# A change to a kernel

A Trainium2 kernel in raw Bass. Each change is traced through the code before it is run; then its result is given, and at the end why.

## The inputs

From the reference program:

~~~python
kernel_name = 'mk_recurrent_d2_jaxref_r8_3e0e69'
~~~

The reference program's inputs, by name, type and shape:

~~~text
L0_attn_x: float32 [8, 512, 128]
L0_attn_Wq: float32 [128, 128]
L0_attn_bq: float32 [128]
L0_attn_Wk: float32 [128, 128]
L0_attn_bk: float32 [128]
L0_attn_Wv: float32 [128, 128]
L0_attn_bv: float32 [128]
L0_attn_Wo: float32 [128, 128]
L0_attn_bo: float32 [128]
L0_ffn_ln_w: float32 [128]
L0_ffn_ln_b: float32 [128]
L0_ffn_router_w: float32 [128, 8]
L0_ffn_gate_w: float32 [8, 128, 256]
L0_ffn_up_w: float32 [8, 128, 256]
L0_ffn_down_w: float32 [8, 256, 128]
L0_ffn_sh_gate: float32 [128, 256]
L0_ffn_sh_up: float32 [128, 256]
L0_ffn_sh_down: float32 [256, 128]
L1_attn_W_in: float32 [128, 256]
L1_attn_conv_w: float32 [256, 1, 4]
L1_attn_conv_b: float32 [256]
L1_attn_W_x: float32 [256, 40]
L1_attn_W_dt: float32 [8, 256]
L1_attn_b_dt: float32 [256]
L1_attn_A_log: float32 [256, 16]
L1_attn_D: float32 [256]
L1_attn_W_out: float32 [256, 128]
L1_ffn_w_gate: int32 [384, 128]
L1_ffn_w_up: int32 [384, 128]
L1_ffn_w_down: int32 [128, 384]
~~~

## The kernel

This version passes the check below. Parts that the changes do not touch are left out, as marked.

~~~python
import concourse.bass as bass
from concourse import mybir
from contextlib import ExitStack
def attention_moe_mamba_ffn(nc, t, out):
    fp32 = mybir.dt.float32
    i32 = mybir.dt.int32
    u32 = mybir.dt.uint32
    ALU = mybir.AluOpType
    ACT = mybir.ActivationFunctionType
    X = mybir.AxisListType.X
    ds = bass.ds
    P = 128
    NB, L, D = t["x"].shape
    TPB = L // P
    NT = NB * TPB
    NE = t["router"].shape[1]
    I = t["gate"].shape[2]
    KI = I // P
    SLOT_TILES = NT + NE
    LN_EPS = 1e-5
    DI = t["W_in"].shape[1]
    KH = DI // P
# ... lines 23 to 26 left out
    HID = t["wg"].shape[1]
    KF = HID // P
# ... lines 29 to 31 left out
    with ctx:
        def sb(name, shape, dt=fp32):
            return ctx.enter_context(nc.sbuf_tensor(name, shape, dt))
        def sem(name):
            return ctx.enter_context(nc.semaphore(name))
# ... lines 37 to 41 left out
        x_all = sb("x_all", [P, NT, D])
# ... lines 43 to 48 left out
        attn_all = sb("attn_all", [P, NT, D])
        const = sb("const", [P, t["const"].shape[1]])
        psum = ctx.enter_context(nc.psum_tensor("psum", [P, 8, 512], fp32))
        stats = sb("stats", [P, NT, 6])
# ... lines 53 to 57 left out
        W_dt = sb("W_dt", [P, DI])
        b_dt = sb("b_dt", [P, KH])
        A = sb("A", [P, KH, NS])
# ... lines 61 to 63 left out
        wgu = sb("wgu", [P, 2 * HID])
        wd = sb("wd", [P, KF, D])
        wi = nf_all[:, :, :].rearrange("p j d -> p (j d)")[:, 0:3 * HID].bitcast(i32)
        xn1T_all = vo_all[:, :, :].rearrange("p j d -> p (j d)")
# ... lines 68 to 89 left out
        bank = [psum[:, i, :] for i in range(8)]
# ... lines 91 to 104 left out
        def mean_var(dve, link, mean, var, tmp, st):
            me, mo = st[:, :, 1], st[:, :, 4]
            link(nc.vector.tensor_tensor(mean, me, mo, ALU.add))
            link(nc.vector.tensor_scalar(mean, mean, 0.5, None, ALU.mult))
            link(nc.vector.tensor_tensor(tmp, me, mo, ALU.subtract))
            link(nc.vector.tensor_tensor(tmp, tmp, tmp, ALU.mult))
            link(nc.vector.tensor_tensor(var, st[:, :, 2], st[:, :, 5], ALU.add))
            link(nc.vector.tensor_scalar(var, var, 1.0 / D, None, ALU.mult))
            link(nc.vector.scalar_tensor_tensor(var, tmp, 0.25, var, ALU.mult, ALU.add))
        with ExitStack() as ph:
# ... lines 115 to 119 left out
            std = sb1("std", [P, 2, NT])
# ... lines 121 to 253 left out
            def _(act):
# ... lines 255 to 265 left out
                def turned_z(b):
                    act.wait_ge(S["zT_ps"], b + 1)
                    nc.scalar.activation(nfT_all[:, b * L:(b + 1) * L], bank[bZ[b % 2]], ACT.Identity,
                                         bias=cols[:, 3:4], scale=cols[:, 2:3]).then_inc(S["nfT"], 1)
                def half_scores(b):
                    act.wait_ge(S["top"], b + 1)
                    nc.scalar.activation(half[:, b * TPB:(b + 1) * TPB], top[:, b * TPB:(b + 1) * TPB], ACT.Tanh,
                                         scale=0.5).then_inc(S["half"], 1)
                def scaled(b):
                    act.wait_ge(S["score"], b + 1)
                    act.wait_ge(S["nf_ps"], b + 1)
                    for i in tiles(b):
                        ins = nc.scalar.activation(nf_rows[:, i, 0:D], bank[bN[b % 2]][:, cols4(i)], ACT.Copy,
                                                   scale=score[:, i:i + 1])
# ... lines 280 to 300 left out
            def _(dve):
                n = [0]
                def link(ins):
                    n[0] += 1
                    ins.then_inc(s_dve, 1)
                    dve.wait_ge(s_dve, n[0])
                def norms(b):
                    dve.wait_ge(s_rs, 1)
                    for i in tiles(b):
                        ins = nc.vector.tensor_scalar(res_all[:, i, :], x_all[:, i, :], mean_r[:, i:i + 1],
                                                      rstd1[:, i:i + 1], ALU.subtract, ALU.mult)
                    ins.then_inc(S["xn"], 1)
# ... lines 313 to 338 left out
                me, mo = stats[:, :, 1], stats[:, :, 4]
# ... lines 340 to 416 left out
        with ExitStack() as ph:
# ... lines 418 to 440 left out
            def at(b, n, c):
                return (b + 1) * names[n] + c
# ... lines 443 to 446 left out
            xT = over[:, 512:512 + 2 * P].rearrange("p (u s) -> p u s", s=P)
# ... lines 448 to 461 left out
            def _(sp):
# ... lines 463 to 480 left out
                for dst, src in [(wi[:, 0:HID], t["wg"]), (wi[:, HID:2 * HID], t["wu"]),
                                 (wi[:, 2 * HID:3 * HID].rearrange("p (k d) -> p k d", d=D),
                                  t["wd"].rearrange("(k p) d -> p k d", p=P))]:
                    sp.dma_start(dst, src).then_inc(s_lw, 16)
                for u in range(SLOT_TILES - XN):
                    sp.wait_ge(E["xT_ps"], u + 1)
                    sp.wait_ge(s_out[u % UN], 16 * (u // UN + 1))
                    sp.dma_start(xs_t[:, u % XN, :], slots(xs_dram, u + XN)).then_inc(s_in[u % XN], 16)
# ... lines 489 to 505 left out
            def _(pe):
# ... lines 507 to 528 left out
                def round_(b, more):
                    def w(n, c):
                        pe.wait_ge(S[n], at(b, n, c))
                    def turn(j):
                        w("p", j + 1)
                        w("pT_sb", j + 1 - 2)
                        for c in range(TPB):
                            ins = nc.tensor.transpose(bank[2 + j % 2][:, c * P:(c + 1) * P],
                                                      PR[:, j % 2, c * P:(c + 1) * P], ident)
                        ins.then_inc(S["pT_ps"], 1)
# ... lines 539 to 583 left out
                def turn_x(u):
                    pe.wait_ge(s_in[u % XN], 16 * (u // XN + 1))
                    if u >= 2:
                        pe.wait_ge(E["xT"], u - 1)
                    else:
                        pe.wait_ge(S["u"], at(NB - 1, "u", TPB - 1 + u))
                    nc.tensor.transpose(bank[u % 2][:, 0:P], xs_t[:, u % XN, 0:D], ident).then_inc(E["xT_ps"], 1)
# ... lines 591 to 593 left out
                def up(u):
                    pe.wait_ge(E["xT"], u + 1)
# ... lines 596 to 644 left out
            def _(act):
                def keys(b):
                    act.wait_ge(S["k_ps"], at(b, "k_ps", 1))
                    act.wait_ge(S["s_ps"], at(b, "s_ps", 0))
                    nc.scalar.activation(k_w[:, :], bank[6], ACT.Identity, bias=cols[:, 1:2]).then_inc(S["k_sb"], 1)
                def tanhs(b, j):
                    act.wait_ge(S["s_ps"], at(b, "s_ps", j + 1))
                    act.wait_ge(S["u"], at(b, "u", j + 1 - 2))
                    nc.scalar.activation(T2[:, j % 2, :], bank[j % 2], ACT.Tanh, scale=0.5).then_inc(S["t2"], 1)
                    act.wait_ge(S["w"], at(b, "w", j + 1 - 2))
                    nc.scalar.activation(T1[:, j % 2, :], bank[j % 2], ACT.Tanh).then_inc(S["t1"], 1)
                def shared(b, k):
                    act.wait_ge(S["shg_ps"], at(b, "shg_ps", k + 1))
                    act.wait_ge(S["sha"], at(b, "sha", k))
                    nc.scalar.activation(sht[:, :], bank[5], ACT.Tanh, scale=0.5).then_inc(S["sht"], 1)
                def round_(b, more):
                    def w(n, c):
                        act.wait_ge(S[n], at(b, n, c))
                    def probs(j):
# ... lines 664 to 667 left out
                        nc.scalar.activation(PR[:, j % 2, :], W[:, j % 2, :], ACT.Exp, bias=nbias[:, j:j + 1],
                                             scale=0.1, accum_out=rsum[:, j:j + 1]).then_inc(S["p"], 1)
                    def turned(j):
                        w("pT_ps", j + 1)
                        w("o_ps", j + 1 - 2)
                        nc.scalar.activation(PT[:, j % 2, :, :], bank[2 + j % 2].rearrange("p (c s) -> p c s", s=P),
                                             ACT.Copy).then_inc(S["pT_sb"], 1)
# ... lines 675 to 700 left out
                def x_out(u):
                    act.wait_ge(E["xT_ps"], u + 1)
                    if u >= 2:
                        act.wait_ge(E["gu_ps"], u - 1)
                    nc.scalar.activation(xT[:, u % 2, :], bank[u % 2][:, 0:P], ACT.Copy).then_inc(E["xT"], 1)
# ... lines 706 to 729 left out
            def _(dve):
# ... lines 731 to 744 left out
                def round_(b, first, more):
                    def w(n, c):
                        dve.wait_ge(S[n], at(b, n, c))
# ... lines 748 to 774 left out
                    def residual():
                        w("shd_ps", 1)
                        nc.vector.tensor_tensor(res_all[:, ds(b * TPB, TPB), :], res_all[:, ds(b * TPB, TPB), :],
                                                bank[7].rearrange("p (j d) -> p j d", d=D), ALU.add).then_inc(S["res"], 1)
# ... lines 779 to 844 left out
        with ExitStack() as ph:
            def sb6(name, shape, dt=fp32):
                return ph.enter_context(nc.sbuf_tensor(name, shape, dt))
            NP = NS // 2
            R = 4
            RA = 2
# ... lines 851 to 860 left out
            dA = psum[:, 0:2 * RA, :].rearrange("p (r n) l -> p r n l", n=2)
            tc_ = sb6("tconv", [P, KH, L])
            xv = sb6("xv", [P, KH, L])
            tf = sb6("tf", [P, L])
            fa = sb6("fa", [P, L])
            hff = sb6("hff", [P, KF, L])
            ssmT = sb6("ssmT", [P, L])
            Cc = sb6("Cc", [P, 2, TPB, NS])
            tg = sb6("tg", [P, L])
            G1 = sb6("G1", [P, 2, L])
            ab = sb6("ab", [P, KH, L])
            rl = sb6("rl", [P, KH, L])
            lg = sb6("lg", [P, KH, L])
            e1 = sb6("e1", [P, KH, L])
            delta = sb6("delta", [P, 2, KH, L])
            du = sb6("du", [P, 2, KH, L])
            acc = sb6("acc", [P, 2, TPB, D])
            skip_sb = sb6("skip_sb", [P, 2, TPB, D])
# ... lines 879 to 885 stand in the diff
            std1 = sb6("std1", [P, NT])
            rs1 = sb6("rs1", [P, NT])
            over = xnT_all[:, :]
# ... lines 889 to 896 stand in the diff
            s_o = sem("p6_out_stored")
            names = {"xv_ps": KH, "yh": KH, "tc": KH, "xv": KH, "ff_ps": KF, "tf": KF, "fa": KF, "hf": KF,
                     "ssm_ps": 1, "ssm": 1, "C_ps": 1, "C": 1, "dn_ps": 1, "tg": 1, "G1": 1, "dt_ps": KH, "rl": KH,
                     "ey": 1, "lg": 1, "e1": 1, "corr": 1, "sp": 1, "delta": 1, "du": 1, "acc_ps": 1, "acc0": 1, "t": 1,
                     "ts": len(ON_ACT), "accP": len(ON_ACT),
                     "dA": 2 * NP, "dbx": 2 * NP, "scan": 2 * NP, "G": NS, "acc": len(ON_DVE) * TPB, "os": 1, "og": 1, "ow": 1}
            S = {n: sem("p6_" + n) for n in names}
            def at(b, n, c):
                return (b + 2) * names[n] + c
            bM, Gb = (4, 5), (6, 7)
# ... lines 907 to 925 left out
            def _(sp):
                def round_(b, p, scan, prep, ahead, end):
                    if prep:
                        sp.wait_ge(S["ssm"], at(b + 1, "ssm", 1))
# ... lines 930 to 932 left out
                    if end:
                        sp.wait_ge(S["ow"], at(b - 1, "ow", 1))
# ... lines 935 to 937 left out
                    if prep:
                        sp.wait_ge(s_bst, (b + 3) * 16)
                        alone(sp)
                        for q in range(NP):
                            if not scan and q == NP // 2:
                                sp.wait_ge(F["sg"], NB)
                            sp.wait_ge(S["dbx"], at(b, "dbx", 2 * q + 2))
                            alone(sp)
                            sp.dma_start(B_pair(q), bt_dram[ds(b + 1, 1), 2 * q:2 * q + 2, :].to_broadcast([P, 2, L]))\
                                .then_inc(s_bld[q], 16)
                rounds(sp, round_)
                sp.wait_ge(s_o, 16 * (NB + 1))
            @block.gpsimd
            def _(pool):
# ... lines 952 to 955 left out
                for b in range(NB):
                    if b >= 2:
                        pool.wait_ge(s_moe[b % 2], 16 * (b // 2))
# ... lines 959 to 964 stand in the diff
                    def sum_scaled(c, i):
                        pool.wait_ge(S["ts"], at(c, "ts", i + 1))
                        pool.wait_ge(S["accP"], at(c, "accP", i if i > 1 else 0))
                        if i == 1:
                            pool.wait_ge(S["og"], at(c - 1, "og", 1))
                        nc.gpsimd.tensor_tensor(accP[:, :, :], ts[:, 0, :, :] if i == 1 else accP[:, :, :],
                                                ts[:, i, :, :], ALU.add).then_inc(S["accP"], 2 if i == 1 else 1)
                    def output():
# ... lines 973 to 978 left out
                        pool.wait_ge(S["G1"], at(b - 1, "G1", 1))
                        nc.gpsimd.tensor_tensor(ow[:, :, :], ow[:, :, :],
                                                G1[:, 1 - p, :].rearrange("p (j d) -> p j d", d=D),
                                                ALU.mult).then_inc(S["og"], 1)
                        pool.wait_ge(S["og"], at(b - 1, "og", 1))
                        nc.gpsimd.tensor_tensor(ow[:, :, :], ow[:, :, :], x_all[:, ds((b - 1) * TPB, TPB), :], ALU.add)\
                            .then_inc(S["ow"], 1)
                    def softplus_high():
                        w("lg", 1)
                        w("rl", KH)
                        w("delta", 0)
                        alone(pool)
                        nc.gpsimd.tensor_tensor(lg[:, :, :], lg[:, :, :], rl[:, :, :], ALU.add).then_inc(S["sp"], 1)
                    def softplus_low():
                        w("e1", 1)
                        nc.gpsimd.tensor_tensor(e1[:, :, :], ab[:, :, :], e1[:, :, :], ALU.add)\
                            .then_inc(S["corr"], 1)
                    def deltas():
                        w("sp", 1)
                        w("corr", 1)
                        pool.wait_ge(S["dA"], at(b, "dA", 0))
                        pool.wait_ge(S["du"], at(b, "du", 0))
                        nc.gpsimd.tensor_tensor(delta[:, 1 - p, :, :], e1[:, :, :], lg[:, :, :], ALU.add)\
                            .then_inc(S["delta"], 1)
                    def drives():
                        w("delta", 1)
                        w("xv", KH)
                        pool.wait_ge(S["dbx"], at(b, "dbx", 0))
                        nc.gpsimd.tensor_tensor(du[:, 1 - p, :, :], delta[:, 1 - p, :, :], xv[:, :, :], ALU.mult)\
                            .then_inc(S["du"], 1)
                    if scan:
                        pool.wait_ge(S["du"], at(b, "du", 1))
                        for q in range(NP):
# ... lines 1012 to 1016 left out
                            if q == 5 and prep:
                                softplus_high()
                            if q == 6 and prep:
                                softplus_low()
                            if q == 7:
                                if prep:
                                    deltas()
                                sum_scaled(b, 1)
                            pool.wait_ge(s_bld[q], (b + 1) * 16)
                            for h in range(KH):
                                i = 2 * q + h
                                pool.wait_ge(S["scan"], at(b, "scan", i + 1 - R))
                                nc.gpsimd.tensor_tensor(dbx[:, i % R, :, :], B_pair(q),
                                                        du[:, p, h:h + 1, :].to_broadcast([P, 2, L]), ALU.mult)\
# ... lines 1031 to 1041 stand in the diff
                        output()
                rounds(pool, round_)
            @block.tensor
            def _(pe):
                def mm(o, l, r, start=True, stop=True):
# ... lines 1047 to 1060 stand in the diff
                        if not scan:
                            return
                        q = n // 2
                        pe.wait_ge(S["scan"], at(b, "scan", 2 * q + 2))
                        drained(pe, b, n - 2)
                        for j in range(TPB):
                            for h in range(KH):
                                ins = mm(bank[Gb[n % 2]][:, j * P:(j + 1) * P],
                                         hring[:, (2 * q + h) % R, n % 2, j * P:(j + 1) * P], W_out[:, h, :],
# ... lines 1070 to 1079 stand in the diff
                        for h in range(KH):
                            ins = mm(bank[bM[0]][0:RX, :], W_x[:, h, :], xv[:, h, :], h == 0, h == KH - 1)
# ... lines 1082 to 1127 stand in the diff
                        first_preparation()
                        return
                    for q in range(NP):
                        if q:
                            project(2 * q - 2)
                            project(2 * q - 1)
                        if prep:
                            if q == 0:
                                ssm()
                                skip()
                            elif q == 1:
# ... lines 1139 to 1145 stand in the diff
                        if q >= 6 and ahead:
                            x_in(b + 2, q - 6)
                    project(NS - 2)
                    project(NS - 1)
                def turn(i):
                    pe.wait_ge(F["xn"], i + 1)
                    if i >= 2:
                        pe.wait_ge(F["xT"], i - 1)
                    for j in range(TPB):
                        ins = nc.tensor.transpose(bank[Gb[i % 2]][:, j * P:(j + 1) * P], xn1[:, i % 4, j, :], ident)
                    ins.then_inc(F["xT_ps"], 1)
                pe.wait_ge(s_set, 1)
                turn(0)
                pe.wait_ge(F["xT"], 1)
                x_in(0, 0)
                x_in(0, 1)
# ... lines 1162 to 1168 stand in the diff
                    for h in range(KH):
                        i = 2 * q + h
                        act.wait_ge(S["scan"], at(b, "scan", i + 1 - RA))
                        for k in range(2):
                            ins = nc.scalar.activation(dA[:, i % RA, k, 1:L], delta[:, p, h, 1:L], ACT.Exp,
                                                       scale=A[:, h, 2 * q + k:2 * q + k + 1])
                        ins.then_inc(S["dA"], 1)
                def gates(i):
                    act.wait_ge(s_moe[i % 2], 16 * (i // 2 + 1))
                    if i >= 2:
                        act.wait_ge(F["sg"], i - 1)
                    nc.scalar.activation(g_w[:, i % 2, :], res_all[:, i * TPB:(i + 1) * TPB, :]
                                         .rearrange("p j d -> p (j d)"), ACT.Silu).then_inc(F["si"], 1)
                def roots(g):
                    act.wait_ge(F["var"], g + 1)
                    c = slice(GROUPS[g][0] * TPB, (GROUPS[g][-1] + 1) * TPB)
                    nc.scalar.activation(std1[:, c], var1[:, c], ACT.Sqrt).then_inc(F["std"], 1)
                def turned(i):
                    act.wait_ge(F["xT_ps"], i + 1)
                    nc.scalar.activation(xn1T_all[:, i * L:(i + 1) * L], bank[Gb[i % 2]], ACT.Copy).then_inc(F["xT"], 1)
                def conv_silu(c, h):
                    act.wait_ge(S["xv_ps"], at(c, "xv_ps", h + 1))
                    act.wait_ge(S["xv"], at(c, "xv", h + 1 - KH))
                    nc.scalar.activation(tc_[:, h, :], bank[bM[h]], ACT.Tanh, bias=convb[:, h:h + 1])\
                        .then_inc(S["tc"], 1)
                    act.wait_ge(S["tc"], at(c, "tc", h + 1))
                    nc.scalar.activation(bank[bM[h]], bank[bM[h]], ACT.Identity, bias=convb[:, h:h + 1])\
                        .then_inc(S["yh"], 1)
                def scale_state(c, p, i):
                    n = ON_ACT[i]
                    act.wait_ge(S["G"], at(c, "G", n + 1))
                    act.wait_ge(S["C"], at(c, "C", 1))
                    act.wait_ge(S["accP"], at(c, "accP", max(i, 1) + 1 - len(ON_ACT)))
                    for j in range(TPB):
                        ins = nc.scalar.activation(ts[:, i, j, :], bank[Gb[n % 2]][:, j * P:(j + 1) * P], ACT.Copy,
# ... lines 1204 to 1214 stand in the diff
                        w("dt_ps", 0)
                        act.wait_ge(s_bst, (b + 2) * 16)
                        nc.scalar.activation(ssmT[0:RX, :], bank[bM[0]][0:RX, :], ACT.Copy).then_inc(S["ssm"], 1)
                    def C_out():
                        w("C_ps", 1)
# ... lines 1220 to 1226 stand in the diff
                        w("dt_ps", h + 1)
# ... lines 1228 to 1235 stand in the diff
                        nc.scalar.activation(ab[:, :, :], ab[:, :, :], ACT.Exp, scale=-1.0).then_inc(S["ey"], 1)
                    def ln_one_plus():
                        w("ey", 1)
                        w("delta", 0)
                        nc.scalar.activation(lg[:, :, :], ab[:, :, :], ACT.Ln, bias=1.0).then_inc(S["lg"], 1)
                    def one_plus():
                        w("ey", 1)
                        w("delta", 0)
                        nc.scalar.activation(e1[:, :, :], ab[:, :, :], ACT.Identity, bias=1.0).then_inc(S["t"], 1)
                    def one_minus():
                        w("t", 1)
                        nc.scalar.activation(e1[:, :, :], e1[:, :, :], ACT.Identity, bias=1.0, scale=-1.0)\
                            .then_inc(S["e1"], 1)
# ... lines 1249 to 1286 stand in the diff
                    for q in range(NP):
                        if scan and q + 1 < NP:
                            decays(b, p, q + 1)
                        if q == 0 and end:
# ... lines 1291 to 1296 stand in the diff
                            ssm_out()
                            skip_out()
                        elif q == 1:
                            C_out()
                            abs_relu(0)
# ... lines 1302 to 1317 stand in the diff
                            decays(b + 1, 1 - p, 0)
                            if ahead:
                                conv_silu(b + 2, 1)
                gates(0)
                roots(0)
                gates(1)
# ... lines 1324 to 1351 stand in the diff
                linked = [0]
                def link(ins):
                    linked[0] += 1
                    ins.then_inc(F["mv"], 1)
                    dve.wait_ge(F["mv"], linked[0])
                def moments(g):
                    c = slice(GROUPS[g][0] * TPB, (GROUPS[g][-1] + 1) * TPB)
                    dve.wait_ge(F["bn"], GROUPS[g][-1] + 1)
                    mean_var(dve, link, mean1[:, c], var1[:, c], tmp1[:, c], stats[:, c, :])
                    nc.vector.tensor_scalar(var1[:, c], var1[:, c], LN_EPS, None, ALU.add).then_inc(F["var"], 1)
                def norms(g):
                    c = slice(GROUPS[g][0] * TPB, (GROUPS[g][-1] + 1) * TPB)
                    dve.wait_ge(F["std"], g + 1)
                    nc.vector.reciprocal(rs1[:, c], std1[:, c]).then_inc(F["rs"], 1)
                    dve.wait_ge(F["rs"], g + 1)
                    for i in GROUPS[g]:
                        if i >= 4:
                            dve.wait_ge(F["xT_ps"], i - 3)
                        for j in range(TPB):
                            k = i * TPB + j
                            ins = nc.vector.tensor_scalar(xn1[:, i % 4, j, :], x_all[:, k, :], mean1[:, k:k + 1],
                                                          rs1[:, k:k + 1], ALU.subtract, ALU.mult)
                        ins.then_inc(F["xn"], 1)
                def round_(b, p, scan, prep, ahead, end):
                    def w(n, c):
                        dve.wait_ge(S[n], at(b + 1, n, c))
                    def ws(n, c):
                        dve.wait_ge(S[n], at(b, n, c))
                    def scans(q):
                        if not scan:
                            return
                        for h in range(KH):
# ... lines 1384 to 1386 left out
                            ws("G", 2 * (q + 1 - 2))
                            nc.vector.tensor_tensor_scan(hring[:, i % R, :, :].rearrange("p n l -> p (n l)"),
                                                         dA[:, i % RA, :, :].rearrange("p n l -> p (n l)"),
                                                         dbx[:, i % R, :, :].rearrange("p n l -> p (n l)"),
                                                         0.0, ALU.mult, ALU.add).then_inc(S["scan"], 1)
                    def add_state(b, p, m):
                        dve.wait_ge(S["G"], at(b, "G", m + 1))
                        if m == 0:
                            dve.wait_ge(S["acc0"], at(b, "acc0", 1))
                            dve.wait_ge(S["C"], at(b, "C", 1))
                            dve.wait_ge(S["os"], at(b - 2, "os", 1))
                        i = ON_DVE.index(m)
                        for j in range(TPB):
                            if i:
                                dve.wait_ge(S["acc"], at(b, "acc", (i - 1) * TPB + j + 1))
                            nc.vector.scalar_tensor_tensor(acc[:, p, j, :], bank[Gb[m % 2]][:, j * P:(j + 1) * P],
# ... lines 1403 to 1452 stand in the diff
                                        add_state(b - 1, 1 - p, m)
                        elif scan:
# ... lines 1455 to 1469 stand in the diff
           "gate": "L0_ffn_gate_w", "up": "L0_ffn_up_w", "down": "L0_ffn_down_w", "sh_gate": "L0_ffn_sh_gate",
           "sh_up": "L0_ffn_sh_up", "sh_down": "L0_ffn_sh_down", "W_in": "L1_attn_W_in", "conv_b": "L1_attn_conv_b",
           "W_x": "L1_attn_W_x", "W_dt": "L1_attn_W_dt", "b_dt": "L1_attn_b_dt", "A_log": "L1_attn_A_log",
# ... lines 1473 to 1499 left out
~~~

## The check

Each version is built for the chip and then run in the instruction-level simulator with its race detector on. The run must end, and the outputs must be finite and agree with the reference within bounds. A version can fail by a data race, a semaphore race, a deadlock, NaN or inf, wrong values, a read of memory that it has not written, or a refusal by the build. The simulator fills memory that was never written with NaN and refuses most reads of bytes that still belong to an earlier tile.

## Change 1, to the kernel above

~~~diff
--- before.py
+++ after.py
@@ -879,7 +879,7 @@
             ts = sb6("ts", [P, len(ON_ACT), TPB, D])
             accP = sb6("accP", [P, TPB, D])
             ow = sb6("ow", [P, TPB, D])
-            GROUPS = ((0,), (1, 2, 3), (4, 5, 6, 7))
+            GROUPS = ((0,), (1, 2), (3, 4, 5, 6, 7))
             mean1 = sb6("mean1", [P, NT])
             var1 = sb6("var1", [P, NT])
             tmp1 = sb6("tmp1", [P, NT])
@@ -889,8 +889,9 @@
             g_w = over[:, 4 * L:6 * L].rearrange("p (r l) -> p r l", l=L)
             sg = over[:, 6 * L:8 * L].rearrange("p (r l) -> p r l", l=L)
             xn1 = ts
-            F = {n: sem("p5_" + n) for n in ("si", "sg", "x1", "bn", "mv", "var", "std", "rs", "xn", "xT_ps", "xT")}
+            F = {n: sem("p5_" + n) for n in ("col", "si", "sg", "x1", "bn", "mv", "var", "std", "rs", "xn", "xT_ps", "xT")}
             s_moe = [sem(f"p5_gathered_{i}") for i in range(2)]
+            s_xd = sem("p5_residual_added")
             s_set = sem("p6_zeros_set")
             s_bst = sem("p6_B_stored")
             s_bld = [sem(f"p6_B_loaded_{q}") for q in range(NP)]
@@ -959,6 +960,11 @@
                     pool.dma_start(res_all[:, b * TPB:(b + 1) * TPB, :],
                                    moe_dram[b * L:(b + 1) * L, :].rearrange("(j p) d -> p j d", p=P),
                                    accum_op=ALU.add).then_inc(s_moe[b % 2], 16)
+                for b in range(1, NB):
+                    pool.wait_ge(F["sg"], b + 1)
+                    pool.dma_start(x_all[:, b * TPB:(b + 1) * TPB, :],
+                                   sg[:, b % 2, :].rearrange("p (j d) -> p j d", d=D), accum_op=ALU.add)\
+                        .then_inc(s_xd, 16)
                 def round_(b, p, scan, prep, ahead, end):
                     def w(n, c):
                         pool.wait_ge(S[n], at(b + 1, n, c))
@@ -1031,11 +1037,6 @@
                                     .then_inc(S["dbx"], 1)
                         if prep:
                             drives()
-                    elif prep:
-                        softplus_high()
-                        softplus_low()
-                        deltas()
-                        drives()
                     elif end:
                         sum_scaled(b - 1, 2)
                         sum_scaled(b - 1, 3)
@@ -1047,14 +1048,15 @@
                     return nc.tensor.matmul(o, l, r, start=start, stop=stop)
                 def x_in(c, h):
                     if h == 0:
-                        pe.wait_ge(S["hf"], at(c, "hf", 0))
+                        pe.wait_ge(S["hf"], at(c - 1, "hf", 0))
                     else:
-                        pe.wait_ge(S["G1"], at(c, "G1", 0))
+                        pe.wait_ge(S["G1"], at(c - 1, "G1", 0))
                     for d in range(TAPS):
                         ins = mm(bank[bM[h]][:, d:L], W_taps[:, TAPS - 1 - d, h * P:(h + 1) * P],
                                  xn1T_all[:, ds(c * L, L - d)], d == 0, d == TAPS - 1)
                     ins.then_inc(S["xv_ps"], 1)
                 def round_(b, p, scan, prep, ahead, end):
+                    bS, bC, bD = (bM[1], bM[1], bM) if scan else (0, 1, (2, 3))
                     def w(n, c):
                         pe.wait_ge(S[n], at(b + 1, n, c))
                     def project(n):
@@ -1070,10 +1072,13 @@
                                          h == 0, h == KH - 1)
                         ins.then_inc(S["G"], 1)
                     def ffn_up(k):
-                        w("rl", KH)
-                        w("hf", k)
-                        mm(bank[bM[0]], wgu[:, k * P:(k + 1) * P], xn1T_all[:, ds((b + 1) * L, L)])
-                        mm(bank[bM[1]], wgu[:, HID + k * P:HID + (k + 1) * P], xn1T_all[:, ds((b + 1) * L, L)])\
+                        if prep:
+                            w("rl", KH)
+                        else:
+                            pe.wait_ge(S["G1"], at(b, "G1", 0))
+                        pe.wait_ge(S["hf"], at(b, "hf", k))
+                        mm(bank[bM[0]], wgu[:, k * P:(k + 1) * P], xn1T_all[:, ds(b * L, L)])
+                        mm(bank[bM[1]], wgu[:, HID + k * P:HID + (k + 1) * P], xn1T_all[:, ds(b * L, L)])\
                             .then_inc(S["ff_ps"], 1)
                     def ssm():
                         w("xv", KH)
@@ -1082,46 +1087,45 @@
                         ins.then_inc(S["ssm_ps"], 1)
                     def C_rows():
                         w("ssm", 1)
-                        w("acc0", 1)
+                        if scan:
+                            w("acc0", 1)
                         for j in range(TPB):
-                            ins = nc.tensor.transpose(bank[bM[1]][:, j * P:(j + 1) * P],
+                            ins = nc.tensor.transpose(bank[bC][:, j * P:(j + 1) * P],
                                                       ssmT[:, j * P:(j + 1) * P], ident)
                         ins.then_inc(S["C_ps"], 1)
                     def dt(h):
                         w("ssm", 1)
-                        if h:
+                        if h and scan:
                             w("C", 1)
-                        mm(bank[bM[h]], W_dt[:, h * P:(h + 1) * P], ssmT[:, :]).then_inc(S["dt_ps"], 1)
+                        mm(bank[bD[h]], W_dt[:, h * P:(h + 1) * P], ssmT[:, :]).then_inc(S["dt_ps"], 1)
                     def skip():
                         for j in range(TPB):
                             for h in range(KH):
-                                ins = mm(bank[bM[1]][:, j * P:(j + 1) * P], xv[:, h, j * P:(j + 1) * P],
+                                ins = mm(bank[bS][:, j * P:(j + 1) * P], xv[:, h, j * P:(j + 1) * P],
                                          W_outD[:, h, :], h == 0, h == KH - 1)
                         ins.then_inc(S["acc_ps"], 1)
                     def ffn_down():
-                        w("hf", KF)
+                        pe.wait_ge(S["hf"], at(b, "hf", KF))
                         for j in range(TPB):
                             for k in range(KF):
                                 ins = mm(bank[bM[1]][:, j * P:(j + 1) * P], hff[:, k, j * P:(j + 1) * P], wd[:, k, :],
                                          k == 0, k == KF - 1)
                         ins.then_inc(S["dn_ps"], 1)
                     def first_preparation():
+                        turn(1)
+                        turn(2)
                         ssm()
+                        dt(0)
+                        dt(1)
                         skip()
                         C_rows()
-                        dt(0)
-                        dt(1)
-                        turn(1)
-                        turn(2)
-                        ffn_up(0)
-                        turn(3)
-                        ffn_up(1)
-                        ffn_up(2)
-                        ffn_down()
                         x_in(b + 2, 0)
                         x_in(b + 2, 1)
-                        for i in GROUPS[2]:
-                            turn(i)
+                        turn(3)
+                        turn(4)
+                        turn(5)
+                        turn(6)
+                        turn(7)
                     if scan and prep and not end:
                         pe.wait_ge(F["xT"], NB)
                     if prep and not scan:
@@ -1139,7 +1143,8 @@
                                 C_rows()
                                 dt(0)
                                 dt(1)
-                            elif q < 5:
+                        if scan:
+                            if 2 <= q < 5:
                                 ffn_up(q - 2)
                             elif q == 5:
                                 ffn_down()
@@ -1162,7 +1167,7 @@
                 rounds(pe, round_)
             @block.scalar
             def _(act):
-                act.wait_ge(s_set, 1)
+                nc.scalar.activation(std1[:, 0:1], b_dt[:, 0:1], ACT.Silu)
                 def decays(b, p, q):
                     if q == 0:
                         act.wait_ge(S["delta"], at(b, "delta", 1))
@@ -1204,11 +1209,12 @@
                                                    scale=Cc[:, p, j, n:n + 1])
                     ins.then_inc(S["ts"], 1)
                 def round_(b, p, scan, prep, ahead, end):
+                    bS, bC, bD = (bM[1], bM[1], bM) if scan else (0, 1, (2, 3))
                     def w(n, c):
                         act.wait_ge(S[n], at(b + 1, n, c))
                     def ffn_tanh(k):
-                        w("ff_ps", k + 1)
-                        w("fa", k)
+                        act.wait_ge(S["ff_ps"], at(b, "ff_ps", k + 1))
+                        act.wait_ge(S["fa"], at(b, "fa", k))
                         nc.scalar.activation(tf[:, :], bank[bM[0]], ACT.Tanh, scale=0.5).then_inc(S["tf"], 1)
                     def ssm_out():
                         w("ssm_ps", 1)
@@ -1220,7 +1226,7 @@
                         drained(act, b - 1, NS - 1)
                         drained(act, b - 1, NS - 2)
                         nc.scalar.activation(Cc[:, 1 - p, :, :],
-                                             bank[bM[1]].rearrange("p (j n) -> p j n", n=P)
+                                             bank[bC].rearrange("p (j n) -> p j n", n=P)
                                              [:, :, RDT + NS:RX], ACT.Copy)\
                             .then_inc(S["C"], 1)
                     def abs_relu(h):
@@ -1228,8 +1234,8 @@
                         w("corr", 0)
                         w("lg", 0)
                         w("delta", 0)
-                        nc.scalar.activation(ab[:, h, :], bank[bM[h]], ACT.Abs, bias=b_dt[:, h:h + 1])
-                        nc.scalar.activation(rl[:, h, :], bank[bM[h]], ACT.Relu, bias=b_dt[:, h:h + 1])\
+                        nc.scalar.activation(ab[:, h, :], bank[bD[h]], ACT.Abs, bias=b_dt[:, h:h + 1])
+                        nc.scalar.activation(rl[:, h, :], bank[bD[h]], ACT.Relu, bias=b_dt[:, h:h + 1])\
                             .then_inc(S["rl"], 1)
                     def exp_neg():
                         w("rl", KH)
@@ -1249,38 +1255,34 @@
                     def skip_out():
                         w("acc_ps", 1)
                         act.wait_ge(S["acc"], at(b - 1, "acc", TPB))
-                        nc.scalar.activation(skip_sb[:, 1 - p, :, :], bank[bM[1]].rearrange("p (j d) -> p j d", d=D),
+                        nc.scalar.activation(skip_sb[:, 1 - p, :, :], bank[bS].rearrange("p (j d) -> p j d", d=D),
                                              ACT.Copy)\
                             .then_inc(S["acc0"], 1)
                     def gate_tanh():
-                        w("dn_ps", 1)
-                        w("G1", 0)
+                        act.wait_ge(S["dn_ps"], at(b, "dn_ps", 1))
+                        act.wait_ge(S["G1"], at(b, "G1", 0))
                         nc.scalar.activation(tg[:, :], bank[bM[1]], ACT.Tanh).then_inc(S["tg"], 1)
                     def first_preparation():
+                        turned(1)
+                        turned(2)
                         ssm_out()
-                        gates(6)
-                        skip_out()
-                        C_out()
                         abs_relu(0)
                         abs_relu(1)
-                        turned(1)
-                        gates(7)
                         exp_neg()
-                        ffn_tanh(0)
-                        turned(2)
                         ln_one_plus()
                         one_plus()
                         one_minus()
-                        ffn_tanh(1)
-                        turned(3)
-                        ffn_tanh(2)
-                        gate_tanh()
+                        skip_out()
+                        C_out()
                         roots(2)
                         decays(b + 1, 1 - p, 0)
                         conv_silu(b + 2, 0)
                         conv_silu(b + 2, 1)
-                        for i in GROUPS[2]:
-                            turned(i)
+                        turned(3)
+                        turned(4)
+                        turned(5)
+                        turned(6)
+                        turned(7)
                     if prep and not scan:
                         first_preparation()
                         return
@@ -1291,6 +1293,10 @@
                             scale_state(b - 1, 1 - p, 3)
                         if scan and 3 <= q < 6:
                             scale_state(b, p, q - 3)
+                        if scan and 2 <= q < 5:
+                            ffn_tanh(q - 2)
+                        if scan and q == 5:
+                            gate_tanh()
                         if not prep:
                             continue
                         if q == 0:
@@ -1302,16 +1308,10 @@
                             abs_relu(1)
                             exp_neg()
                         elif q == 2:
-                            ffn_tanh(0)
                             ln_one_plus()
                         elif q == 3:
-                            ffn_tanh(1)
                             one_plus()
                             one_minus()
-                        elif q == 4:
-                            ffn_tanh(2)
-                        elif q == 5:
-                            gate_tanh()
                         elif q == 6 and ahead:
                             conv_silu(b + 2, 0)
                         elif q == 7:
@@ -1324,28 +1324,39 @@
                 turned(0)
                 gates(2)
                 gates(3)
+                roots(1)
+                gates(4)
                 conv_silu(0, 0)
-                roots(1)
+                gates(5)
                 conv_silu(0, 1)
-                gates(4)
-                gates(5)
+                gates(6)
+                gates(7)
                 rounds(act, round_)
             @block.vector
             def _(dve):
-                nc.vector.memset(ssmT[:, :], 0.0)
-                nc.vector.memset(dA[:, :, :, 0:1], 0.0).then_inc(s_set, 1)
+                nc.vector.memset(ssmT[:, :], 0.0).then_inc(s_set, 1)
                 def rows_of(a, i):
                     return a[:, i * TPB:(i + 1) * TPB, :].rearrange("p j d -> p (j d)")
                 def residual(i):
                     dve.wait_ge(F["si"], i + 1)
-                    if i >= 2:
-                        dve.wait_ge(F["x1"], i - 1)
                     nc.vector.tensor_tensor(sg[:, i % 2, :], g_w[:, i % 2, :], rows_of(attn_all, i), ALU.mult)\
                         .then_inc(F["sg"], 1)
                     dve.wait_ge(F["sg"], i + 1)
                     nc.vector.tensor_tensor(rows_of(x_all, i), rows_of(x_all, i), sg[:, i % 2, :], ALU.add)\
                         .then_inc(F["x1"], 1)
                     dve.wait_ge(F["x1"], i + 1)
+                    row_stats(i)
+                def gated(i):
+                    dve.wait_ge(F["si"], i + 1)
+                    if i == 2:
+                        dve.wait_ge(F["x1"], 1)
+                    elif i > 2:
+                        dve.wait_ge(s_xd, 16 * (i - 2))
+                    nc.vector.tensor_tensor(sg[:, i % 2, :], g_w[:, i % 2, :], rows_of(attn_all, i), ALU.mult)\
+                        .then_inc(F["sg"], 1)
+                def row_stats(i):
+                    if i:
+                        dve.wait_ge(s_xd, 16 * i)
                     for j in range(i * TPB, (i + 1) * TPB):
                         ins = nc.vector.bn_stats(stats[:, j, :], x_all[:, j, :])
                     ins.then_inc(F["bn"], 1)
@@ -1403,50 +1414,78 @@
                                                            Cc[:, p, j, m:m + 1],
                                                            acc[:, p, j, :] if i else skip_sb[:, p, j, :],
                                                            ALU.mult, ALU.add).then_inc(S["acc"], 1)
-                    def conv_gate():
-                        w("acc_ps", 0)
-                        w("du", 0)
-                        for h in range(KH):
-                            w("yh", h + 1)
-                            nc.vector.scalar_tensor_tensor(xv[:, h, :], tc_[:, h, :], 1.0, bank[bM[h]],
-                                                           ALU.add, ALU.mult).then_inc(S["xv"], 1)
+                    def conv_gate(h):
+                        if h == 0:
+                            w("acc_ps", 0)
+                            w("du", 0)
+                        w("yh", h + 1)
+                        nc.vector.scalar_tensor_tensor(xv[:, h, :], tc_[:, h, :], 1.0, bank[bM[h]],
+                                                       ALU.add, ALU.mult).then_inc(S["xv"], 1)
+                    def first_columns():
+                        w("C", 1)
+                        w("acc0", 1)
+                        w("rl", KH)
+                        nc.vector.memset(dA[:, :, :, 0:1], 0.0).then_inc(F["col"], 1)
+                    def softplus_high():
+                        w("lg", 1)
+                        w("rl", KH)
+                        nc.vector.tensor_tensor(lg[:, :, :], lg[:, :, :], rl[:, :, :], ALU.add).then_inc(S["sp"], 1)
+                    def softplus_low():
+                        w("e1", 1)
+                        nc.vector.tensor_tensor(e1[:, :, :], ab[:, :, :], e1[:, :, :], ALU.add).then_inc(S["corr"], 1)
+                    def deltas():
+                        w("sp", 1)
+                        w("corr", 1)
+                        nc.vector.tensor_tensor(delta[:, 1 - p, :, :], e1[:, :, :], lg[:, :, :], ALU.add)\
+                            .then_inc(S["delta"], 1)
+                    def drives():
+                        w("delta", 1)
+                        nc.vector.tensor_tensor(du[:, 1 - p, :, :], delta[:, 1 - p, :, :], xv[:, :, :], ALU.mult)\
+                            .then_inc(S["du"], 1)
                     def ffn_hidden(k):
-                        w("tf", k + 1)
-                        w("hf", k)
+                        ws("tf", k + 1)
+                        ws("hf", k)
                         nc.vector.scalar_tensor_tensor(fa[:, :], tf[:, :], 1.0, bank[bM[0]], ALU.add, ALU.mult)\
                             .then_inc(S["fa"], 1)
-                        w("fa", k + 1)
-                        w("dn_ps", 0)
+                        ws("fa", k + 1)
+                        ws("dn_ps", 0)
                         nc.vector.scalar_tensor_tensor(hff[:, k, :], fa[:, :], 0.5, bank[bM[1]], ALU.mult, ALU.mult)\
                             .then_inc(S["hf"], 1)
                     def gate():
-                        w("tg", 1)
-                        dve.wait_ge(S["og"], at(b, "og", 0))
-                        nc.vector.scalar_tensor_tensor(G1[:, 1 - p, :], tg[:, :], 1.0, bank[bM[1]], ALU.add, ALU.mult)\
+                        ws("tg", 1)
+                        dve.wait_ge(S["og"], at(b - 1, "og", 0))
+                        nc.vector.scalar_tensor_tensor(G1[:, p, :], tg[:, :], 1.0, bank[bM[1]], ALU.add, ALU.mult)\
                             .then_inc(S["G1"], 1)
                     def first_preparation():
-                        conv_gate()
-                        norms(1)
-                        residual(4)
-                        residual(5)
-                        ffn_hidden(0)
-                        residual(6)
-                        residual(7)
+                        conv_gate(0)
+                        gated(4)
+                        row_stats(3)
+                        conv_gate(1)
+                        gated(5)
+                        row_stats(4)
+                        gated(6)
+                        row_stats(5)
+                        gated(7)
+                        row_stats(6)
+                        row_stats(7)
                         moments(2)
-                        ffn_hidden(1)
-                        ffn_hidden(2)
-                        gate()
+                        first_columns()
+                        softplus_high()
+                        softplus_low()
+                        deltas()
+                        drives()
                         norms(2)
                     if prep and not scan:
                         first_preparation()
                         return
                     for q in range(NP):
                         scans(q)
-                        if prep and 3 <= q < 6:
+                        if scan and 3 <= q < 6:
                             ffn_hidden(q - 3)
                         if q == 0:
                             if prep:
-                                conv_gate()
+                                conv_gate(0)
+                                conv_gate(1)
                             if end:
                                 for m in (NS - 2, NS - 1):
                                     if m in ON_DVE:
@@ -1455,15 +1494,18 @@
                             for m in (2 * q - 2, 2 * q - 1):
                                 if m in ON_DVE:
                                     add_state(b, p, m)
-                        if prep and q == 6:
+                        if scan and q == 6:
                             gate()
                 residual(0)
                 moments(0)
                 norms(0)
-                residual(1)
-                residual(2)
-                residual(3)
+                gated(1)
+                gated(2)
+                row_stats(1)
+                row_stats(2)
                 moments(1)
+                gated(3)
+                norms(1)
                 rounds(dve, round_)
 _RENAME = {"x": "L0_attn_x", "Wv": "L0_attn_Wv", "bq": "L0_attn_bq", "bk": "L0_attn_bk", "bv": "L0_attn_bv",
            "bo": "L0_attn_bo", "ln_w": "L0_ffn_ln_w", "ln_b": "L0_ffn_ln_b", "router": "L0_ffn_router_w",
~~~

### Trace

1. Hunks in order.
 - GROUPS becomes (0), (1,2), (3..7).
 - A new semaphore `F["col"]`, never waited on in the printed lines, and one new `s_xd`.
 - Pool: for b = 1..NB-1, an accumulating DMA from `sg[:, b % 2]` into `x_all`, each adding 16 to `s_xd`.
 - Pool's softplus branch for the first preparation is removed.
 - PE: the FFN in round b moves from block b+1 to block b; the first preparation uses banks 0, 1, 2 and 3; turns are reordered.
 - ACT: the `s_set` wait becomes a warm-up Silu into `std1`; the FFN tanhs move; gates are reordered.
 - DVE: the `dA` memset moves into `first_columns`; `gated`, `row_stats` and a DVE softplus are added.

2. FFN shift. In scan round b, `ffn_up(k)` waits `at(b,"hf",k)` and `x_in(b+2,0)` waits `at(b+1,"hf",0)`, which means that FFN b is complete. `x_in(b+2,1)` waits for G1 through b, and DVE issues `gate()` at q = 6. For `x_in(0,·)` the threshold is lower than for `x_in(1,·)`, whose `at(0,"hf",0)` means no FFN yet done. `gate` writes `G1[:, p]` for b, and `output` reads `G1[:, 1 - p]` for b-1 after `at(b-1,"G1",1)`. The reuse of a slot is held by `at(b - 1, "og", 0)`, so output b-2 is finished. The indices agree.

3. Does the last scan round lose its guard on banks 4 and 5? `w("rl", KH)` is dropped there, but no preparation runs, and `at(b,"G1",0)` means that the previous gate has read bank 5. With prep, the dt readers of both banks end with `rl`, so `ffn_up(0)` cannot overwrite them early.

4. First-preparation banks. skip writes bank 0, C bank 1, dt banks 2 and 3. The memset of column 0 covers banks 0 to 3 and waits for C, acc0 and both rl, so all readers have ended. `decays(0)` needs `delta`, whose instruction follows the memset on DVE's FIFO; its increment therefore comes after the memset. The absence of a wait on `col` is closed through that chain, since the scan waits for dA from ACT.

5. The removed `act.wait_ge(s_set, 1)`: does `ssm_out` overtake the memset of `ssmT`? PE waits `s_set` before `turn(0)`, and `ssm_out` waits for `ssm_ps` from PE afterwards. Ordered. The warm-up Silu writes `std1[:,0:1]`, later rewritten by `roots(0)` on the same engine. The load of `b_dt` lies in lines left out.

6. `x_in(1,·)` now comes before `turn(3)`, whose wait used to give xT ≥ 2. Is `xn1T_all` for block 1 ready? `dt(0)` waits `w("ssm", 1)`, and ACT issues `turned(1)` and `turned(2)` before `ssm_out`; ACT is FIFO, so the ssm increment covers them.

7. Deadlock through the prologue. ACT: gates 0, roots(0), gates 1, turned(0), gates 2, 3, roots(1), gates 4, conv(0,0), gates 5, conv(0,1), gates 6, 7. DVE: gated 1, 2, row_stats 1, 2, moments(1), gated 3, norms(1), conv_gate(0), gated 4, row_stats 3, conv_gate(1), gated 5 and so on. gates(4) needs sg ≥ 3, given by gated(2). gates(5) needs sg ≥ 4, given by gated(3), before norms(1). gates(6) needs sg ≥ 5 from gated(4), which needs conv_gate(0), whose conv_silu(0,0) is already past. gates(7) needs gated(5), after conv_silu(0,1). roots(2) needs moments(2), after gated(7) and si 8. No cycle appears.

8. `xn1` slots: norms(2) at i = 7 waits xT_ps ≥ 4, and PE's `turn(3)` needs xn ≥ 4, reached with i = 3. No cycle there either.

9. The new DMA stream. Pool runs
 `pool.wait_ge(F["sg"], b + 1)` then `pool.dma_start(x_all..., accum_op=ALU.add).then_inc(s_xd, 16)`.
 Trip b = 1 waits sg ≥ 2 and is issued after gated(1). Trip b = 2 waits sg ≥ 3. gated(2) needs si 3 and `dve.wait_ge(F["x1"], 1)`; x1 is the first residual's semaphore and says nothing of DMA 1. gates(3)'s wait is on sg, again not on `s_xd`. So is DMA 1 forced to finish before DMA 2 is issued? No line waits for `s_xd` ≥ 16 between them.

10. With both in flight, DVE runs `row_stats(1)`: `dve.wait_ge(s_xd, 16 * i)`, that is ≥ 16. The Trainium skill, on why a DMA increments by 16, says that each of up to 16 engines posts its own +1 and that two DMAs in flight on one semaphore can let the wait pass before the earlier has landed. For example, 12 from DMA 1 and 4 from DMA 2 give 16, while part of block 1 is not yet added. The same queue does not help: the skill says that nothing orders DMAs across the 16 engines.

11. A middle trip. gated(3) waits `s_xd` ≥ 16 before overwriting slot 1, but only after row_stats(2) has waited for 32, when two DMAs exist and both must be complete; that one is sound. DMA 3 needs sg ≥ 4, so it comes after 32. gated(4) waits 32, already met, and issues DMA 4 while DMA 3 may be in flight. Then row_stats(3) waits 48, with DMA 3 and DMA 4 able to mix. The later trips repeat this: gated(5) needs 48, which the mix can satisfy early. On the last trips, row_stats(6) waits 96 with DMA 7 possibly in flight; row_stats(7) at 112 is a full total.

12. Contrast with the gather stream beside it: `s_moe[b % 2]` has two semaphores, and `pool.wait_ge(s_moe[b % 2], 16 * (b // 2))` keeps one DMA per semaphore in flight. `s_xd` has neither measure.

13. Weighing. The FFN shift, the bank changes and the moved memset close. The fault met first is the wait `s_xd >= 16` in `row_stats(1)`, which increments of DMA 1 and DMA 2 can both meet. The stale read of `x_all` would be its consequence, as a data race, but the ambiguous wait is the root. The forecast is a semaphore race.

Verdict before the run: it fails with a semaphore race (chance of passing: 9 in 100).

### Result

The version failed with a semaphore race.

~~~text
SemaphoreRace: DVE (I-7786) waits for semaphore $204 p5_residual_added >= 16, which can be met by Pool (I-4619) (incremented it to 16) and also by Pool (I-4621) (incremented it to 32): on hardware the wait may pass after either.
~~~

## Trying a fix

Steps 9 and 10 found this fault. The message's DVE wait I-7786, `s_xd` ($204) >= 16, is `row_stats(1)`'s; Pool I-4619 and I-4621 are DMAs 1 and 2. A Pool wait for the previous total before each issue orders the counts and also closes step 11's later mixes, without another semaphore.

~~~diff
--- before.py
+++ after.py
@@ -962,4 +962,6 @@
                                    accum_op=ALU.add).then_inc(s_moe[b % 2], 16)
                 for b in range(1, NB):
+                    if b >= 2:
+                        pool.wait_ge(s_xd, 16 * (b - 1))
                     pool.wait_ge(F["sg"], b + 1)
                     pool.dma_start(x_all[:, b * TPB:(b + 1) * TPB, :],
~~~

Each DMA b from 2 on is issued only after all 16 * (b - 1) increments, so no later increment can fill an earlier count in `row_stats` or `gated`. The new wait depends only on a DMA already issued, which waits for nothing further, so it closes no cycle. No semaphore or memory is added. What remains is a second fault hidden by this one, in the moved softplus, the shifted FFN or the reordered prologue; a pass is likelier. Chance of passing: 80 in 100.

The patched version passed the check.

The run confirms that one DMA in flight on `s_xd` removes the ambiguous wait, and that no fault hidden by it shows in this check; the patched version was not run on a chip. The patch cures the fault and keeps the whole change. It gives up the overlap of two successive residual DMAs, which two semaphores chosen by `b % 2` could keep. No run tested the softplus, FFN or prologue hunks alone.

## Why change 1 failed

The rule is in both the message and the Trainium skill: on a semaphore that two in-flight DMAs share, a count short of their full total does not tell which of them has landed. Before the change, `residual(i)` did the add on DVE, and `dve.wait_ge(F["x1"], i + 1)` ordered `bn_stats` after it. On a chip the fault could do harm: the skill reports stale data in this pattern, so `bn_stats` could read rows not yet added to.

The trace in hindsight. The forecast was right. Steps 9 and 10 decided it, and step 11's later pairs recount correctly: 48 with DMA 4 possibly in flight, 96 with DMA 7, and 112 as a full total of seven.

Step 2 overstates in "so output b-2 is finished": `og` is incremented by the multiply, and the add that increments `ow` comes after it. That multiply is the only reader of `G1` in the printed lines, so on those the closure stands.

Step 4's "the scan waits for dA from ACT" rests on left-out lines, as step 5's load of `b_dt` does by its own statement. The failing result names neither the FFN shift nor the banks. The patched version keeps both and passes, which agrees with the trace that they close, as far as this check reaches.

To carry over. When engine adds become a stream of DMAs on one semaphore, check for each wait that every DMA it does not count is issued after that wait, or after the full count of the DMAs it does count was waited for, or uses a separate semaphore. A Pool wait on the buffer-ready semaphore `sg` supplies that only where DVE raises `sg` after such a wait, as it does for DMA 3 (after the wait for 32) and does not for DMA 2.
